# A change to a kernel

A Trainium2 kernel in raw Bass. Each change is traced through the code before it is run; then its result is given, and at the end why.

## The inputs

The reference program's inputs, by name, type and shape:

~~~text
L0_attn_x: float32 [8, 512, 256]
L0_attn_w_dq: float32 [192, 256]
L0_attn_w_uq: float32 [256, 192]
L0_attn_w_dkv: float32 [64, 256]
L0_attn_w_uk: float32 [256, 64]
L0_attn_w_uv: float32 [256, 64]
L0_attn_w_qr: float32 [1024, 192]
L0_attn_w_kr: float32 [1024, 256]
L0_attn_w_out: float32 [256, 256]
L0_ffn_gate_weight: float32 [32, 256]
L0_ffn_gate_up_proj: float32 [32, 192, 256]
L0_ffn_down_proj: float32 [32, 256, 96]
L0_ffn_merge_groups: int32 [32]
L0_ffn_dominant_experts: int32 [8]
L0_c: float32 [8, 256]
L0_wmod: float32 [256, 1536]
~~~

## The kernel

This version passes the check below. Parts that the changes do not touch are left out, as marked.

~~~python
from contextlib import ExitStack
import numpy as np
import concourse.bass as bass
from concourse import mybir
ALU = mybir.AluOpType
ACT = mybir.ActivationFunctionType
AX_X = mybir.AxisListType.X
F32 = mybir.dt.float32
F32R = mybir.dt.float32r
BF16 = mybir.dt.bfloat16
I32 = mybir.dt.int32
P = 128
B, S, E = 8, 512, 256
H, HD, RD = 16, 16, 64
HALF = RD // 2
CQ, CKV = 192, 64
HG = 4
NG = H // HG
DK = RD + HD
TT = S // P
EC = E // P
SCALE = float(1.0 / np.sqrt(DK))
EPS = 1e-5
NX, TOPK, G, FI = 32, 8, 8, 96
FT = G * FI // P
NROPE = 2 * P
NQ = NG * NROPE + H * HD
MASKED = -1.0e30
PT_N = [S - j * P for j in range(TT)]
PT_OFF = [sum(HG * n for n in PT_N[:j]) for j in range(TT)]
PT_COLS = sum(HG * n for n in PT_N)
ST_JOBS = [(0, 0, 1), (0, 1, 1), (0, 2, 1), (0, 3, 1), (1, 0, 1), (1, 1, 1), (1, 2, 1), (1, 3, 1),
           (2, 0, 2), (2, 2, 2), (3, 0, 4)]
NST = len(ST_JOBS)
MAX_JOBS = []
for _h in (0, 2):
    MAX_JOBS += [[(_h, 3)], [(_h, 0), (_h, 2)], [(_h + 1, 3)], [(_h + 1, 0), (_h + 1, 2)], [(_h, 1), (_h + 1, 1)]]
NMAX = len(MAX_JOBS)
MAX_FROM = 4
FULL_RING, PROB_RING, OT_BANKS = 4, 2, 2
FUSE = [(c, at, min(512, NQ - at)) for c in range(EC) for at in range(0, NQ, 512)]
def project_steps(ahead, g, between=()):
    out = [("rope", ahead, g, 0), *between, ("rope", ahead, g, 1)]
    if g % 2 == 0:
        out.append(("content", ahead, g))
    return out + [("heads", ahead, g)]
def attend_steps(g, maxima):
    out, at = [], 0
    for n in range(NST):
        out.append(("score", 0, g, n))
        if n in (7, 9, 10):
            out.append(("value", 0, g, ST_JOBS[n][0] - 1))
        if n >= MAX_FROM:
            take = (len(maxima) * (n - MAX_FROM + 1)) // (NST - MAX_FROM)
            out += maxima[at:take]
            at = take
    return out + [("value", 0, g, TT - 1)]
def all_maxima(ahead, g):
    return [("maxima", ahead, g, i) for i in range(NMAX)]
def setup_steps():
    out = [("stats1", 0), ("mod",), ("gates",), ("norm1", 0), ("turn1", 0, 0), ("turn1", 0, 1)]
    out += [("fuse", i) for i in range(len(FUSE))]
    out += [("latent", 0)] + project_steps(0, 0) + [("values", 0, 0), ("values", 0, 1)]
    return out + all_maxima(0, 0) + project_steps(0, 1) + [("shift", 0, 0), ("split_ffn",)]
def body_steps(last):
    def next_batch(*steps):
        return [] if last else list(steps)
    out = [("loads", 0)] + next_batch(("load_next", 1)) + attend_steps(0, all_maxima(0, 1))
    out += project_steps(0, 2, [("shift", 0, 1)]) + [("attn_out", 0, 0)]
    out += next_batch(("stats1", 1)) + attend_steps(1, all_maxima(0, 2))
    out += project_steps(0, 3, [("shift", 0, 2)]) + [("attn_out", 0, 1)]
    out += next_batch(("norm1", 1)) + attend_steps(2, all_maxima(0, 3)) + [("attn_out", 0, 2)]
    out += next_batch(("turn1", 1, 0), ("turn1", 1, 1)) + [("shift", 0, 3)]
    out += next_batch(("latent", 1), *project_steps(1, 0))
    out += attend_steps(3, next_batch(*all_maxima(1, 0))) + [("attn_out", 0, 3)]
    out += next_batch(("values", 1, 0), ("values", 1, 1), ("rope", 1, 1, 0))
    out += [("mix", 0, 0), ("mix", 0, 1), ("stats2", 0), ("norm2", 0)]
    out += next_batch(("shift", 1, 0), ("rope", 1, 1, 1), ("heads", 1, 1))
    out += [("turn2", 0, 0), ("turn2", 0, 1), ("logits", 0, 0), ("logits", 0, 1), ("top", 0)]
    out += [("gate", 0, 0), ("up", 0, 0), ("gate", 0, 1), ("up", 0, 1), ("turn_w", 0)]
    for k in range(2, FT):
        out += [("weigh", 0, k - 2), ("gate", 0, k), ("up", 0, k)]
    return out + [("weigh", 0, FT - 2), ("weigh", 0, FT - 1), ("down", 0, 0), ("down", 0, 1), ("store", 0)]
def banks_of(step):
    kind = step[0]
    if kind in ("rope", "content"):
        return 2
    return int(kind in ("mod", "gates", "turn1", "turn2", "fuse", "latent", "values", "maxima", "shift", "mix",
                        "logits", "gate", "up", "turn_w", "weigh", "down"))
def ring_places(steps):
    place, n = {}, 0
    for s in steps:
        for i in range(banks_of(s)):
            place[(*s, i) if banks_of(s) > 1 else s] = n
            n += 1
    return place, n
SETUP, FIRST, LAST = setup_steps(), body_steps(False), body_steps(True)
PLACES = {}
for _name, _steps in (("setup", SETUP), ("body", FIRST), ("last", LAST)):
    PLACES[_name] = ring_places(_steps)
NSETUP, NBODY = PLACES["setup"][1], PLACES["body"][1]
assert NBODY % FULL_RING == 0
class Count:
    def __init__(self, sem, per, by=1):
        self.sem, self.per, self.by = sem, per, by
    def at(self, b, ahead, k):
        return b * (self.per * self.by) + (ahead * self.per + k + 1) * self.by
def block_program(nc, x, wu_t, w_dq, wk_t, wdkv_t, wuk_t, wuv_t, wo_p, gw_t, gup_t, dn_t, groups, chosen,
                  c_t, wmod, cos_t, sin_t, out):
    gates_dram = nc.dram_tensor("gates_scratch", [B, 2 * E], F32, kind="Internal").ap()
    ctx = ExitStack()
    with ctx:
        def sb(name, shape, dt=F32):
            return ctx.enter_context(nc.sbuf_tensor(name, shape, dt))
        def sem(name):
            return ctx.enter_context(nc.semaphore(name))
        wq_hi, wq_lo = sb("wq_hi", [P, EC, NQ], F32R), sb("wq_lo", [P, EC, NQ], F32R)
        wk_hi, wk_lo = sb("wk_hi", [P, EC, NG * NROPE], F32R), sb("wk_lo", [P, EC, NG * NROPE], F32R)
        wd_hi, wd_lo = sb("wd_hi", [P, EC, CKV], F32R), sb("wd_lo", [P, EC, CKV], F32R)
        gu_hi, gu_lo = sb("gu_hi", [P, EC, 2 * G * FI], F32R), sb("gu_lo", [P, EC, 2 * G * FI], F32R)
        gw_hi, gw_lo = sb("gw_hi", [P, EC, NX], F32R), sb("gw_lo", [P, EC, NX], F32R)
# ... lines 122 to 131 left out
        xn = sb("xn", [P, TT, E])
        xr = sb("xr", [P, TT, E])
        hf = sb("hf", [P, EC, S])
# ... lines 135 to 138 left out
        rot = sb("rot", [P, 2, 4, S])
        con = sb("con", [P, 2, S])
        qh = sb("qh", [P, 2, HG, S], F32R)
        kh = sb("kh", [P, 2, HG, S], F32R)
        pt = sb("pt", [P, PT_COLS])
        act = pt[:, 0:FT * S].rearrange("p (k s) -> p k s", k=FT)
        on = sb("on", [P, NG, S])
        small = sb("small", [P, 256])
        norm_bc, norm_r = hf[:, 0, :], hf[:, 1, :]
        sum2 = hf[:, 0, :].rearrange("p (t e) -> p t e", t=2)
        th = on[:, 0:2, :]
        wT = sb("wT", [2 * NX, S], F32R)
        mcol = sb("mcol", [P, 2, HG * TT])
        nm = sb("nm", [HG * TT, 2, P])
        stat, mv = small[:, 0:24].rearrange("p (t k) -> p t k", t=TT), small[:, 24:32].rearrange("p (t k) -> p t k", t=TT)
# ... lines 154 to 161 left out
        gid = small[0:2 * NX, 100:101]
        idx_sb = sb("idx_sb", [1, G], I32)
        grp_i = sb("grp_i", [2 * NX, 1], I32)
        gclamp = on[0:B, 2:4, :]
        wmod_st = pt[:, 0:EC * 6 * E].rearrange("p (c n) -> p c n", c=EC)
        wk_st = pt[:, EC * 6 * E:EC * 6 * E + 2 * NG * NROPE].rearrange("p (c n) -> p c n", c=EC)
        gu_st = pt[:, 0:EC * 2 * G * FI].rearrange("p (c n) -> p c n", c=EC)
        rot_flat = rot[:, :, :, :].rearrange("p a b s -> p (a b s)")
        wu_st = rot_flat[:, 0:2 * NQ].rearrange("p (c n) -> p c n", c=2)
        wdq_st = rot_flat[:, 2 * NQ:2 * NQ + 2 * E].rearrange("p (c n) -> p c n", c=2)
        wd_st = rot_flat[:, 3200:3200 + EC * CKV].rearrange("p (c n) -> p c n", c=EC)
        gw_st = rot_flat[:, 3400:3400 + EC * NX].rearrange("p (c n) -> p c n", c=EC)
        gnum = on[:, :, :].rearrange("p a s -> p (a s)")[:, 0:G * FI]
        full = [ctx.enter_context(nc.psum_tensor(f"full{i}", [P, 512], F32)) for i in range(FULL_RING)]
        prob = [ctx.enter_context(nc.psum_tensor(f"prob{i}", [P, 512], F32)) for i in range(PROB_RING)]
        ot = [ctx.enter_context(nc.psum_tensor(f"ot{i}", [P, 512], F32)) for i in range(OT_BANKS)]
# ... lines 178 to 182 left out
        gates_stored = sem("gates_stored")
        stored = Count(sem("stored"), 1, 16)
        NHD = 6
        heads_loaded = [Count(sem(f"heads_loaded{i}"), NG // 2, 16 * NHD) for i in range(2)]
        shift_loaded = [Count(sem(f"shift_loaded{i}"), NG // 2, 16 * HG) for i in range(2)]
        full_sem, prob_sem = sem("full_filled"), sem("prob_filled")
        prob_filled = Count(prob_sem, NG * NST)
        value_added = Count(sem("value_added"), NG * TT)
        stats_read = [Count(sem(f"stats{i}_read"), 1) for i in (1, 2)]
# ... lines 192 to 195 left out
        lo_ready = [Count(sem(f"h{i}_lo_ready"), EC) for i in (1, 2)]
# ... lines 197 to 200 left out
        attn_ready = Count(sem("attn_ready"), NG)
        mix_gated = Count(sem("mix_gated"), 2)
        mix_added = Count(sem("mix_added"), 2)
# ... lines 204 to 215 left out
        inner_ready = Count(sem("inner_ready"), FT)
        down_gated = Count(sem("down_gated"), 2)
        down_added = Count(sem("down_added"), 2)
        dve_setup = sem("dve_setup")
        keys_split, key_ones = sem("keys_split"), sem("key_ones")
# ... lines 221 to 235 left out
        def full_value(b, part, place):
            if part == "setup":
                return place + 1
            return b * NBODY + (NSETUP + place + 1)
        def bank(part, place):
            return full[(place if part == "setup" else NSETUP + place) % FULL_RING]
        def wait_full(e, b, part, step):
            place = PLACES[part][0][step]
            e.wait_ge(full_sem, full_value(b, part, place))
            return bank(part, place)
        def wait(e, count, b, ahead, k):
            v = count.at(b, ahead, k)
            if not isinstance(v, int) or v > 0:
                e.wait_ge(count.sem, v)
        def wait_alone(e, count, b, ahead, k):
            wait(e, count, b, ahead, k)
            e.sem_inc(waits_passed, 1)
# ... lines 253 to 271 left out
        ORDER = {part: sorted(PLACES[part][0], key=PLACES[part][0].get) for part in PLACES}
        SETUP_READ = {("mod",): 2, ("gates",): 4, **{("fuse", i): 6 + i for i in range(6)}}
        def take_bank(e, b, part, step):
            place = PLACES[part][0][step]
            back = place - FULL_RING
            if back >= 0:
                prev, shift = ORDER[part][back], 0
            elif part == "setup":
                prev = None
            elif isinstance(b, int) and b == 0:
                prev, shift = ORDER["setup"][back], 0
            else:
                prev, shift = ORDER["body"][back], -1
            if prev is not None:
                if prev in SETUP_READ:
                    e.wait_ge(dve_setup, SETUP_READ[prev])
                else:
                    count, ahead, k = reader(prev)
                    wait(e, count, b, ahead + shift, k)
            return bank(part, place)
        def parts(program):
            def run(e):
                program(e, 0, "setup", SETUP)
                program(e, 0, "body", FIRST)
                with e.Fori(1, B - 1) as b:
                    program(e, b, "body", FIRST)
                program(e, B - 1, "last", LAST)
            return run
        def head_value(b, ahead, g):
            ahead, g = ahead + g // NG, g % NG
            return g % 2, ahead, g // 2
        def wait_parity(e, counts, b, ahead, g):
            par, ahead, k = head_value(b, ahead, g)
            wait(e, counts[par], b, ahead, k)
        block = ctx.enter_context(nc.Block())
        @block.sync
        def _(sp):
            def x_rows(b, ahead):
                return x[bass.ds(b + ahead, 1), :, :].rearrange("o (t p) e -> p (o t) e", p=P)
# ... lines 311 to 327 left out
            sp.dma_start(idx_sb[:, :], chosen).then_inc(ld_idx, 16)
            sp.wait_ge(ld_idx, 16)
            sp.wait_ge(dve_setup, 4)
            for g in range(G):
                xp = sp.value_load(idx_sb[0:1, g:g + 1], min_val=0, max_val=NX - 1)
                src = gup_t[bass.ds(xp, 1), :, :].rearrange("o (c p) n -> p (o c) n", p=P)
                for half in range(2):
                    at = half * G * FI + g * FI
                    sp.dma_start(gu_st[:, :, at:at + FI], src[:, :, half * FI:(half + 1) * FI]).then_inc(ld_ffn, 16)
                for r in range(0, FI, 32):
                    row = g * FI + r
                    sp.dma_start(dn[row % P:row % P + 32, row // P, :],
                                 dn_t[bass.ds(xp, 1), r:r + 32, :].rearrange("o r e -> (o r) e")).then_inc(ld_ffn, 16)
            sp.dma_start(gates_dram, gclamp[:, 0, :]).then_inc(gates_stored, 16)
            sp.wait_ge(gates_stored, 16)
            sp.wait_ge(key_ones, 1)
            def program(sp, b, part, steps):
                for step in steps:
                    kind, ahead = step[0], step[1] if len(step) > 1 else 0
                    if kind == "heads":
                        g = step[2]
                        par, head_ahead, k = head_value(b, ahead, g)
                        wait_alone(sp, prob_filled, b, ahead, (g - 2) * NST + NST - 1)
                        for t, dst in ((0, kh), (1, qh)):
                            wait_alone(sp, rope_ready, b, ahead, 2 * g + t)
                            wait_alone(sp, con_ready, b, ahead, 2 * (g // 2) + t)
                            for half, slot in ((0, 0), (1, 3)):
                                sp.dma_start(dst[half * HALF:(half + 1) * HALF, par, :, :].bitcast(F32),
                                             rot[:, t, slot, :]).then_inc(heads_loaded[par].sem, 16)
                            row = (g % 2) * HG * HD
                            sp.dma_start(dst[RD:DK, par, :, :].bitcast(F32), con[row:row + HG * HD, t, :])\
                              .then_inc(heads_loaded[par].sem, 16)
                    elif kind == "shift":
                        g = step[2]
                        wait_alone(sp, nm_ready, b, ahead, g)
                        for h in range(HG):
                            sp.dma_start(qh[DK:DK + 1, g % 2, h, :].bitcast(F32).rearrange("o (q t) -> o q t", q=TT),
                                         nm[h * TT:(h + 1) * TT, g % 2, :]).then_inc(shift_loaded[g % 2].sem, 16)
                    elif kind == "loads":
                        wait_alone(sp, stored, b, ahead - 1, 0)
                        wait_alone(sp, down_gated, b, ahead - 1, 1)
                        sp.dma_start(xr[:, :, :], x_rows(b, ahead)).then_inc(res_loaded.sem, 16)
                        sp.dma_start(gate_bc[:, :], gates_dram[bass.ds(b + ahead, 1), :].broadcast_to([P, 2 * E]))\
                          .then_inc(gate_loaded.sem, 16)
                    elif kind == "load_next":
                        if isinstance(b, int) and b == 0:
                            sp.wait_ge(full_sem, full_value(0, "setup", PLACES["setup"][0][("turn1", 0, 1)]))
                        else:
                            sp.wait_ge(full_sem, full_value(b, "body", PLACES["body"][0][("turn2", 0, 1)] - NBODY))
                            sp.sem_inc(waits_passed, 1)
                        sp.dma_start(xn[:, :, :], x_rows(b, ahead)).then_inc(x_loaded.sem, 16)
                    elif kind == "store":
                        wait_alone(sp, down_added, b, ahead, 1)
                        sp.dma_start(out[bass.ds(b + ahead, 1), :, :].rearrange("o (t p) e -> p (o t) e", p=P),
                                     xr[:, :, :]).then_inc(stored.sem, 16)
# ... lines 383 to 385 left out
        def _(pool):
            pool.memset(ident[:, :], 0.0).then_inc(pool_setup, 1)
            pool.memset(mask_qk[:, :], 0.0).then_inc(pool_setup, 1)
            pool.memset(mask_kq[:, :], 0.0).then_inc(pool_setup, 1)
            pool.memset(half_neg[:, :], -0.5)
            pool.memset(vals[:, :, :, :], 1.0)
            pool.wait_ge(pool_setup, 3)
            pool.affine_select(out=ident[:, :], in_=ident[:, :], compare_op=ALU.not_equal, fill=1.0, base=0,
                               pattern=[[-1, P]], channel_multiplier=1).then_inc(pool_setup, 1)
            pool.affine_select(out=mask_qk[:, :], in_=mask_qk[:, :], compare_op=ALU.is_ge, fill=MASKED, base=0,
                               pattern=[[-1, P]], channel_multiplier=1)
            pool.affine_select(out=mask_kq[:, :], in_=mask_kq[:, :], compare_op=ALU.is_ge, fill=MASKED, base=0,
                               pattern=[[1, P]], channel_multiplier=-1)
            pool.iota(gnum.rearrange("p (g i) -> p g i", g=G), pattern=[[1, G], [0, FI]], base=0,
                      channel_multiplier=0, allow_small_or_imprecise_dtypes=True).then_inc(pool_setup, 1)
            pool.wait_ge(pool_setup, 5)
            pool.tensor_copy(ident_b[:, :], ident[:, :]).then_inc(consts_ready, 1)
            def program(pool, b, part, steps):
                for step in steps:
                    kind, ahead = step[0], step[1] if len(step) > 1 else 0
                    if kind in ("norm1", "norm2"):
                        i = int(kind[-1]) - 1
                        wait(pool, var_ready[i], b, ahead, 0)
                        pool.tensor_tensor(rstd, veps, half_neg[:, :], ALU.pow).then_inc(rstd_ready[i].sem, 1)
                    elif kind == "rope":
                        g, t = step[2:]
                        wait(pool, rotated, b, ahead, 2 * g + t)
                        pool.tensor_tensor(rot[:, t, 0, :], rot[:, t, 0, :], rot[:, t, 2, :], ALU.subtract)
                        pool.tensor_tensor(rot[:, t, 3, :], rot[:, t, 3, :], rot[:, t, 1, :], ALU.add)\
                            .then_inc(rope_ready.sem, 1)
            parts(program)(pool)
        @block.scalar
        def _(sc):
# ... lines 419 to 425 left out
            def program(sc, b, part, steps):
                for step in steps:
# ... lines 428 to 433 left out
                    elif kind == "split_ffn":
                        sc.wait_ge(ld_ffn, 16 * 5 * G)
                        for k in range(EC):
                            sc.activation(gu_hi[:, k, :], gu_st[:, k, :], ACT.Copy).then_inc(act_setup, 1)
                        sc.wait_ge(dve_setup, 13)
                    elif kind in ("turn1", "turn2"):
                        i, c = int(kind[-1]) - 1, step[2]
                        if kind == "turn1" and part == "setup" and c == 0:
                            sc.wait_ge(dve_setup, 3)
                        if i == 0:
                            wait(sc, lo_ready[1], b, ahead - 2, c)
                            wait(sc, attn_ready, b, ahead - 1, NG - 2)
                        else:
                            wait(sc, lo_ready[0], b, ahead + 1 if part == "body" else ahead, c)
                            wait(sc, attn_ready, b, ahead, NG - 1)
                        ps = wait_full(sc, b, part, step)
                        sc.activation(hf[:, c, :], ps[:, :], ACT.Identity,
                                      scale=modT[:, 4 * i + 2 + c, bass.ds(b + ahead, 1)],
                                      bias=modT[:, 4 * i + c, bass.ds(b + ahead, 1)]).then_inc(turned[i].sem, 1)
                    elif kind == "latent":
                        wait(sc, vals_ready, b, ahead - 1, 1)
                        ps = wait_full(sc, b, part, step)
                        sc.activation(ckv[:, :], ps[0:CKV, :], ACT.Copy).then_inc(latent_ready.sem, 1)
                    elif kind == "values":
                        i = step[2]
# ... lines 459 to 471 left out
                    elif kind == "shift":
                        g = step[2]
                        par, back, k = head_value(b, ahead - 1, g - 2 + NG)
                        wait(sc, shift_loaded[par], b, back, k)
                        ps = wait_full(sc, b, part, step)
                        sc.activation(nm[:, g % 2, :], ps[0:HG * TT, 0:P], ACT.Copy, scale=-1.0)\
                          .then_inc(nm_ready.sem, 1)
                    elif kind == "score":
                        g, n = step[2:]
                        j, h0, nh = ST_JOBS[n]
                        at, cols = PT_OFF[j] + h0 * PT_N[j], nh * PT_N[j]
                        wait(sc, value_added, b, ahead, (g - 1) * TT + j)
                        wait(sc, prob_filled, b, ahead, g * NST + n)
                        sc.activation(pt[:, at:at + cols], prob[(g * NST + n) % PROB_RING][:, 0:cols], ACT.Exp,
                                      scale=SCALE).then_inc(exp_ready.sem, 1)
# ... lines 487 to 500 left out
        def _(ve):
            chained = [0]
            def chain(instruction):
                chained[0] += 1
                instruction.then_inc(setup_chain, 1)
                ve.wait_ge(setup_chain, chained[0])
            ve.memset(kh[64:96, :, :, :].bitcast(F32), 1.0).then_inc(key_ones, 1)
            ve.wait_ge(act_setup, 1)
            chain(ve.scalar_tensor_tensor(scT[:, :, :], scT[:, :, :], 1.0, ct[:, :, :], ALU.add, ALU.mult))
            ve.tensor_scalar(scT[:, :, :], scT[:, :, :], 0.5, None, ALU.mult).then_inc(dve_setup, 1)
            ve.wait_ge(act_setup, 5)
            ve.tensor_tensor(wd_lo[:, :, :], wd_st, wd_hi[:, :, :], ALU.subtract)
            for k in range(EC):
                ve.tensor_tensor(wk_lo[:, k, :], wk_st[:, k, :], wk_hi[:, k, :], ALU.subtract)
            ve.tensor_tensor(gw_lo[:, :, :], gw_st, gw_hi[:, :, :], ALU.subtract).then_inc(keys_split, 1)
            def program(ve, b, part, steps):
                for step in steps:
# ... lines 518 to 540 left out
                    elif kind == "fuse":
# ... lines 542 to 545 left out
                        ve.tensor_tensor(wq_lo[:, ec, c0:c0 + n], ps[:, 0:n], wq_hi[:, ec, c0:c0 + n],
                                         ALU.subtract).then_inc(dve_setup, 1)
                    elif kind == "split_ffn":
                        for k in range(EC):
                            ve.wait_ge(act_setup, 12 + k)
                            ve.tensor_tensor(gu_lo[:, k, :], gu_st[:, k, :], gu_hi[:, k, :], ALU.subtract)\
                              .then_inc(dve_setup, 1)
                    elif kind in ("stats1", "stats2"):
                        i = int(kind[-1]) - 1
                        src = xr if i else xn
                        if i:
                            wait_alone(ve, mix_added, b, ahead, 1)
                        else:
                            wait_alone(ve, x_loaded, b, ahead, 0)
                        for t in range(TT):
                            last = ve.bn_stats(stat[:, t, :], src[:, t, :])
                        last.then_inc(stats_read[i].sem, 1)
                        wait_alone(ve, stats_read[i], b, ahead, 0)
                        for t in range(TT):
                            last = ve.bn_aggr(mv[:, t, :], stat[:, t, :])
                        last.then_inc(aggregated[i].sem, 1)
                        wait(ve, aggregated[i], b, ahead, 0)
                        ve.tensor_scalar(veps, mv[:, :, 1], EPS, None, ALU.add).then_inc(var_ready[i].sem, 1)
                    elif kind in ("norm1", "norm2"):
                        i = int(kind[-1]) - 1
# ... lines 571 to 576 left out
                    elif kind in ("turn1", "turn2"):
                        i, c = int(kind[-1]) - 1, step[2]
                        hi, lo = ((h1_hi, h1_lo), (h2_hi, h2_lo))[i]
                        wait(ve, turned[i], b, ahead, c)
                        ve.tensor_copy(hi[:, c, :], hf[:, c, :]).then_inc(hi_ready[i].sem, 1)
                        wait(ve, hi_ready[i], b, ahead, c)
                        ve.tensor_tensor(lo[:, c, :], hf[:, c, :], hi[:, c, :], ALU.subtract)\
                          .then_inc(lo_ready[i].sem, 1)
                    elif kind == "rope":
                        g, t = step[2:]
                        if part == "setup" and t == 0:
                            ve.wait_ge(ld_tab, 32)
                        wait_parity(ve, heads_loaded, b, ahead - 1, g - 1 + NG)
                        first = wait_full(ve, b, part, (*step, 0))
                        ve.tensor_tensor(rot[:, t, 0, :], first[:, :], cos_sb[:, :], ALU.mult)
                        ve.tensor_tensor(rot[:, t, 1, :], first[:, :], sin_sb[:, :], ALU.mult)
                        second = wait_full(ve, b, part, (*step, 1))
                        ve.tensor_tensor(rot[:, t, 2, :], second[:, :], sin_sb[:, :], ALU.mult)
                        ve.tensor_tensor(rot[:, t, 3, :], second[:, :], cos_sb[:, :], ALU.mult)\
                          .then_inc(rotated.sem, 1)
# ... lines 597 to 622 left out
                    elif kind == "mix":
# ... lines 624 to 631 left out
                        wait(ve, mix_gated, b, ahead, i)
                        ve.tensor_tensor(xr[:, 2 * i:2 * i + 2, :], xr[:, 2 * i:2 * i + 2, :], sum2[:, :, :], ALU.add)\
                          .then_inc(mix_added.sem, 1)
                        wait(ve, mix_added, b, ahead, i)
                    elif kind == "logits":
                        i = step[2]
                        ps = wait_full(ve, b, part, step)
# ... lines 639 to 686 left out
                    elif kind == "down":
# ... lines 688 to 693 left out
                        ve.tensor_tensor(xr[:, 2 * i:2 * i + 2, :], xr[:, 2 * i:2 * i + 2, :], sum2[:, :, :], ALU.add)\
                          .then_inc(down_added.sem, 1)
                        wait(ve, down_added, b, ahead, i)
            parts(program)(ve)
        @block.tensor
        def _(pe):
            def three(ps, whi, wlo, xhi, xlo):
                for c in range(EC):
                    pe.matmul(ps, wlo(c), xhi(c), start=c == 0, stop=False)
                    pe.matmul(ps, whi(c), xlo(c), start=False, stop=False)
                    last = pe.matmul(ps, whi(c), xhi(c), start=False, stop=c == EC - 1)
                return last
            def columns(hi, lo, c0, n):
                return (lambda c: hi[:, c, c0:c0 + n]), (lambda c: lo[:, c, c0:c0 + n])
            rows1 = (lambda c: h1_hi[:, c, :]), (lambda c: h1_lo[:, c, :])
            rows2 = (lambda c: h2_hi[:, c, :]), (lambda c: h2_lo[:, c, :])
            def program(pe, b, part, steps):
                for step in steps:
# ... lines 712 to 740 left out
                    elif kind in ("turn1", "turn2"):
# ... lines 742 to 746 left out
                        for t in range(TT):
                            last = pe.transpose(ps[:, t * P:(t + 1) * P], xn[:, t, c * P:(c + 1) * P], ident[:, :])
                        last.then_inc(full_sem, 1)
                    elif kind == "latent":
                        if part == "setup":
                            pe.wait_ge(keys_split, 1)
                            pe.wait_ge(ld_small, 16 * 5)
                        wait(pe, lo_ready[0], b, ahead, EC - 1)
                        ps = take_bank(pe, b, part, step)
                        three(ps[0:CKV, :], *columns(wd_hi, wd_lo, 0, CKV), *rows1).then_inc(full_sem, 1)
                    elif kind == "rope":
                        g, t = step[2:]
                        hi, lo = ((wk_hi, wk_lo), (wq_hi, wq_lo))[t]
                        if part == "setup" and t == 1:
                            pe.wait_ge(dve_setup, 11)
                        for half in range(2):
                            ps = take_bank(pe, b, part, (*step, half))
# ... lines 764 to 800 left out
                    elif kind == "score":
# ... lines 802 to 808 left out
                        wait(pe, exp_ready, b, ahead, g * NST + n - PROB_RING)
                        for i in range(nh):
                            h, at = h0 + i, i * PT_N[j]
                            pe.matmul(ps[:, at:at + PT_N[j]], kh[0:DK + 1, par, h, j * P:(j + 1) * P].bitcast(F32),
                                      qh[0:DK + 1, par, h, j * P:S].bitcast(F32), start=True, stop=False)
                            last = pe.matmul(ps[:, at:at + P], ident_b[:, :], mask_kq[:, :], start=False, stop=True)
                        last.then_inc(prob_sem, 1)
                    elif kind == "value":
                        g, j = step[2:]
                        if j == 0:
                            wait(pe, vals_ready, b, ahead, 1)
                            wait(pe, attn_ready, b, ahead, g - OT_BANKS)
                        jobs = [n for n in range(NST) if ST_JOBS[n][0] == j]
                        wait(pe, exp_ready, b, ahead, g * NST + jobs[-1])
                        o = ot[g % OT_BANKS]
                        for h in range(HG):
                            at = PT_OFF[j] + h * PT_N[j]
                            last = pe.matmul(o[32 * h:32 * h + 32, j * P:S], vals[:, j, HG * g + h, :],
                                             pt[:, at:at + PT_N[j]], start=j == 0, stop=j == TT - 1)
                        last.then_inc(value_added.sem, 1)
                    elif kind == "mix":
                        i = step[2]
                        wait(pe, attn_ready, b, ahead, NG - 1)
                        ps = take_bank(pe, b, part, step)
                        for t in range(2):
                            tok = (2 * i + t) * P
                            for g in range(NG):
                                last = pe.matmul(ps[:, t * E:(t + 1) * E], on[:, g, tok:tok + P], wo[:, g, :],
                                                 start=g == 0, stop=g == NG - 1)
                        last.then_inc(full_sem, 1)
                    elif kind == "logits":
                        i = step[2]
                        wait(pe, lo_ready[1], b, ahead, EC - 1)
                        ps = take_bank(pe, b, part, step)
                        for t in range(2):
                            tok = (2 * i + t) * P
                            last = three(ps[:, t * NX:(t + 1) * NX],
                                         lambda c: h2_hi[:, c, tok:tok + P], lambda c: h2_lo[:, c, tok:tok + P],
                                         lambda c: gw_hi[:, c, :], lambda c: gw_lo[:, c, :])
                        last.then_inc(full_sem, 1)
                    elif kind in ("gate", "up"):
                        k = step[2]
                        if isinstance(b, int) and b == 0 and kind == "gate" and k == 0:
                            pe.wait_ge(dve_setup, 13)
                        ps = take_bank(pe, b, part, step)
                        at = (kind == "up") * G * FI + k * P
# ... lines 855 to 861 left out
                    elif kind == "weigh":
# ... lines 863 to 865 left out
                        pe.matmul(ps[:, :], spread[:, k * P:(k + 1) * P], wT[:, :], start=True, stop=True)\
                          .then_inc(full_sem, 1)
                    elif kind == "down":
                        i = step[2]
                        wait(pe, inner_ready, b, ahead, FT - 1)
                        ps = take_bank(pe, b, part, step)
                        for t in range(2):
                            tok = (2 * i + t) * P
                            for k in range(FT):
                                last = pe.matmul(ps[:, t * E:(t + 1) * E], act[:, k, tok:tok + P], dn[:, k, :],
                                                 start=k == 0, stop=k == FT - 1)
                        last.then_inc(full_sem, 1)
            parts(program)(pe)
_OUT = (B, S, E)
def kernel(L0_attn_x, L0_attn_w_dq, L0_attn_w_uq, L0_attn_w_dkv, L0_attn_w_uk, L0_attn_w_uv, L0_attn_w_qr,
# ... lines 881 to 884 left out
    def rope_rows(w):
        w = np.asarray(w)
        return w.reshape(NG, HG, 2, HALF, w.shape[1]).transpose(0, 2, 3, 1, 4).reshape(NG * NROPE, w.shape[1])
    def content_rows(w):
        w = np.asarray(w)
        return w.reshape(NG, HG, HD, w.shape[1]).transpose(0, 2, 1, 3).reshape(H * HD, w.shape[1])
# ... lines 891 to 914 left out
    for name, a in data.items():
        a = np.ascontiguousarray(a)
        arrays[f"{name}_dram"] = a
        args.append(nc.dram_tensor(f"{name}_dram", a.shape, mybir.dt.from_np(a.dtype), kind="ExternalInput").ap())
    out = nc.dram_tensor("out_dram", _OUT, F32, kind="ExternalOutput").ap()
# ... lines 920 to 923 left out
~~~

## The check

Each version is built for the chip and then run in the instruction-level simulator with its race detector on. The run must end, and the outputs must be finite and agree with the reference within bounds. A version can fail by a data race, a semaphore race, a deadlock, NaN or inf, wrong values, a read of memory that it has not written, or a refusal by the build. The simulator fills memory that was never written with NaN and refuses most reads of bytes that still belong to an earlier tile. The race detector takes semaphore waits and drains, with what follows from them, as order. Queue order serves between TensorE's matmuls and transposes, except in the row-tile case below; on another engine it does not order a compute instruction's write after an earlier compute instruction's read, whatever the distance. It also counts as data races, when nothing orders them, two engines on one PSUM bank and 32-partition quadrant, reads included; two matmuls from different row tiles of one tiling mode into one bank and quadrant; and two Pool instructions in which different Q7 cores both read or both write the same 16 partitions, the cores being counted from each operand's start partition. A wait on an engine's compute instruction covers its earlier compute instructions. Most reads of SBUF or PSUM bytes last written under another tensor's name are refused, padding included.

## Change 1, to the kernel above

~~~diff
--- before.py
+++ after.py
@@ -27,8 +27,8 @@
 NQ = NG * NROPE + H * HD
 MASKED = -1.0e30
 PT_N = [S - j * P for j in range(TT)]
-PT_OFF = [sum(HG * n for n in PT_N[:j]) for j in range(TT)]
-PT_COLS = sum(HG * n for n in PT_N)
+PT_OFF = [(j % 2) * HG * PT_N[0] for j in range(TT)]
+PT_COLS = HG * (PT_N[0] + PT_N[1])
 ST_JOBS = [(0, 0, 1), (0, 1, 1), (0, 2, 1), (0, 3, 1), (1, 0, 1), (1, 1, 1), (1, 2, 1), (1, 3, 1),
            (2, 0, 2), (2, 2, 2), (3, 0, 4)]
 NST = len(ST_JOBS)
@@ -36,11 +36,11 @@
 for _h in (0, 2):
     MAX_JOBS += [[(_h, 3)], [(_h, 0), (_h, 2)], [(_h + 1, 3)], [(_h + 1, 0), (_h + 1, 2)], [(_h, 1), (_h + 1, 1)]]
 NMAX = len(MAX_JOBS)
-MAX_FROM = 4
+MAX_FROM = 5
 FULL_RING, PROB_RING, OT_BANKS = 4, 2, 2
 FUSE = [(c, at, min(512, NQ - at)) for c in range(EC) for at in range(0, NQ, 512)]
 def project_steps(ahead, g, between=()):
-    out = [("rope", ahead, g, 0), *between, ("rope", ahead, g, 1)]
+    out = [("rope", ahead, g, 0), ("rotate", ahead, g, 0), *between, ("rope", ahead, g, 1), ("rotate", ahead, g, 1)]
     if g % 2 == 0:
         out.append(("content", ahead, g))
     return out + [("heads", ahead, g)]
@@ -69,18 +69,19 @@
     out += project_steps(0, 2, [("shift", 0, 1)]) + [("attn_out", 0, 0)]
     out += next_batch(("stats1", 1)) + attend_steps(1, all_maxima(0, 2))
     out += project_steps(0, 3, [("shift", 0, 2)]) + [("attn_out", 0, 1)]
-    out += next_batch(("norm1", 1)) + attend_steps(2, all_maxima(0, 3)) + [("attn_out", 0, 2)]
+    out += next_batch(("norm1", 1)) + attend_steps(2, all_maxima(0, 3))
     out += next_batch(("turn1", 1, 0), ("turn1", 1, 1)) + [("shift", 0, 3)]
-    out += next_batch(("latent", 1), *project_steps(1, 0))
+    out += next_batch(("latent", 1), *project_steps(1, 0)) + [("attn_out", 0, 2)]
     out += attend_steps(3, next_batch(*all_maxima(1, 0))) + [("attn_out", 0, 3)]
-    out += next_batch(("values", 1, 0), ("values", 1, 1), ("rope", 1, 1, 0))
+    out += next_batch(("values", 1, 0), ("values", 1, 1), ("rope", 1, 1, 0), ("rotate", 1, 1, 0))
     out += [("mix", 0, 0), ("mix", 0, 1), ("stats2", 0), ("norm2", 0)]
-    out += next_batch(("shift", 1, 0), ("rope", 1, 1, 1), ("heads", 1, 1))
-    out += [("turn2", 0, 0), ("turn2", 0, 1), ("logits", 0, 0), ("logits", 0, 1), ("top", 0)]
-    out += [("gate", 0, 0), ("up", 0, 0), ("gate", 0, 1), ("up", 0, 1), ("turn_w", 0)]
-    for k in range(2, FT):
-        out += [("weigh", 0, k - 2), ("gate", 0, k), ("up", 0, k)]
-    return out + [("weigh", 0, FT - 2), ("weigh", 0, FT - 1), ("down", 0, 0), ("down", 0, 1), ("store", 0)]
+    out += next_batch(("shift", 1, 0), ("rope", 1, 1, 1))
+    out += [("turn2", 0, 0), ("turn2", 0, 1)] + next_batch(("rotate", 1, 1, 1), ("heads", 1, 1))
+    out += [("logits", 0, 0), ("logits", 0, 1), ("top", 0)]
+    out += [("gate", 0, 0), ("up", 0, 0), ("gate", 0, 1), ("up", 0, 1), ("turn_w", 0), ("gate", 0, 2), ("up", 0, 2)]
+    for k in range(3, FT):
+        out += [("weigh", 0, k - 3), ("gate", 0, k), ("up", 0, k)]
+    return out + [("weigh", 0, k) for k in range(FT - 3, FT)] + [("down", 0, 0), ("down", 0, 1), ("store", 0)]
 def banks_of(step):
     kind = step[0]
     if kind in ("rope", "content"):
@@ -144,7 +145,7 @@
         act = pt[:, 0:FT * S].rearrange("p (k s) -> p k s", k=FT)
         on = sb("on", [P, NG, S])
         small = sb("small", [P, 256])
-        norm_bc, norm_r = hf[:, 0, :], hf[:, 1, :]
+        norm_bc, norm_r = sb("norm_bc", [P, S])[:, :], sb("norm_r", [P, S])[:, :]
         sum2 = hf[:, 0, :].rearrange("p (t e) -> p t e", t=2)
         th = on[:, 0:2, :]
         wT = sb("wT", [2 * NX, S], F32R)
@@ -162,16 +163,16 @@
         gid = small[0:2 * NX, 100:101]
         idx_sb = sb("idx_sb", [1, G], I32)
         grp_i = sb("grp_i", [2 * NX, 1], I32)
-        gclamp = on[0:B, 2:4, :]
+        gclamp = rot[0:B, 1, 2:4, :]
         wmod_st = pt[:, 0:EC * 6 * E].rearrange("p (c n) -> p c n", c=EC)
-        wk_st = pt[:, EC * 6 * E:EC * 6 * E + 2 * NG * NROPE].rearrange("p (c n) -> p c n", c=EC)
+        wk_st = on[:, :, :].rearrange("p g s -> p (g s)").rearrange("p (c n) -> p c n", c=EC)
         gu_st = pt[:, 0:EC * 2 * G * FI].rearrange("p (c n) -> p c n", c=EC)
         rot_flat = rot[:, :, :, :].rearrange("p a b s -> p (a b s)")
         wu_st = rot_flat[:, 0:2 * NQ].rearrange("p (c n) -> p c n", c=2)
         wdq_st = rot_flat[:, 2 * NQ:2 * NQ + 2 * E].rearrange("p (c n) -> p c n", c=2)
         wd_st = rot_flat[:, 3200:3200 + EC * CKV].rearrange("p (c n) -> p c n", c=EC)
         gw_st = rot_flat[:, 3400:3400 + EC * NX].rearrange("p (c n) -> p c n", c=EC)
-        gnum = on[:, :, :].rearrange("p a s -> p (a s)")[:, 0:G * FI]
+        gnum = hf[:, :, :].rearrange("p a s -> p (a s)")[:, 0:G * FI]
         full = [ctx.enter_context(nc.psum_tensor(f"full{i}", [P, 512], F32)) for i in range(FULL_RING)]
         prob = [ctx.enter_context(nc.psum_tensor(f"prob{i}", [P, 512], F32)) for i in range(PROB_RING)]
         ot = [ctx.enter_context(nc.psum_tensor(f"ot{i}", [P, 512], F32)) for i in range(OT_BANKS)]
@@ -328,6 +329,7 @@
             sp.dma_start(idx_sb[:, :], chosen).then_inc(ld_idx, 16)
             sp.wait_ge(ld_idx, 16)
             sp.wait_ge(dve_setup, 4)
+            sp.dma_start(gates_dram, gclamp[:, 0, :]).then_inc(gates_stored, 16)
             for g in range(G):
                 xp = sp.value_load(idx_sb[0:1, g:g + 1], min_val=0, max_val=NX - 1)
                 src = gup_t[bass.ds(xp, 1), :, :].rearrange("o (c p) n -> p (o c) n", p=P)
@@ -338,7 +340,6 @@
                     row = g * FI + r
                     sp.dma_start(dn[row % P:row % P + 32, row // P, :],
                                  dn_t[bass.ds(xp, 1), r:r + 32, :].rearrange("o r e -> (o r) e")).then_inc(ld_ffn, 16)
-            sp.dma_start(gates_dram, gclamp[:, 0, :]).then_inc(gates_stored, 16)
             sp.wait_ge(gates_stored, 16)
             sp.wait_ge(key_ones, 1)
             def program(sp, b, part, steps):
@@ -407,7 +408,7 @@
                         i = int(kind[-1]) - 1
                         wait(pool, var_ready[i], b, ahead, 0)
                         pool.tensor_tensor(rstd, veps, half_neg[:, :], ALU.pow).then_inc(rstd_ready[i].sem, 1)
-                    elif kind == "rope":
+                    elif kind == "rotate":
                         g, t = step[2:]
                         wait(pool, rotated, b, ahead, 2 * g + t)
                         pool.tensor_tensor(rot[:, t, 0, :], rot[:, t, 0, :], rot[:, t, 2, :], ALU.subtract)
@@ -439,13 +440,11 @@
                     elif kind in ("turn1", "turn2"):
                         i, c = int(kind[-1]) - 1, step[2]
                         if kind == "turn1" and part == "setup" and c == 0:
-                            sc.wait_ge(dve_setup, 3)
+                            sc.wait_ge(dve_setup, 5)
                         if i == 0:
-                            wait(sc, lo_ready[1], b, ahead - 2, c)
-                            wait(sc, attn_ready, b, ahead - 1, NG - 2)
+                            wait(sc, down_added, b, ahead - 2, 1)
                         else:
-                            wait(sc, lo_ready[0], b, ahead + 1 if part == "body" else ahead, c)
-                            wait(sc, attn_ready, b, ahead, NG - 1)
+                            wait(sc, mix_added, b, ahead, 1)
                         ps = wait_full(sc, b, part, step)
                         sc.activation(hf[:, c, :], ps[:, :], ACT.Identity,
                                       scale=modT[:, 4 * i + 2 + c, bass.ds(b + ahead, 1)],
@@ -480,7 +479,7 @@
                         g, n = step[2:]
                         j, h0, nh = ST_JOBS[n]
                         at, cols = PT_OFF[j] + h0 * PT_N[j], nh * PT_N[j]
-                        wait(sc, value_added, b, ahead, (g - 1) * TT + j)
+                        wait(sc, value_added, b, ahead, g * TT + j - 2)
                         wait(sc, prob_filled, b, ahead, g * NST + n)
                         sc.activation(pt[:, at:at + cols], prob[(g * NST + n) % PROB_RING][:, 0:cols], ACT.Exp,
                                       scale=SCALE).then_inc(exp_ready.sem, 1)
@@ -504,7 +503,8 @@
                 chained[0] += 1
                 instruction.then_inc(setup_chain, 1)
                 ve.wait_ge(setup_chain, chained[0])
-            ve.memset(kh[64:96, :, :, :].bitcast(F32), 1.0).then_inc(key_ones, 1)
+            ve.memset(kh[64:P, :, :, :].bitcast(F32), 1.0)
+            ve.memset(qh[64:P, :, :, :].bitcast(F32), 0.0).then_inc(key_ones, 1)
             ve.wait_ge(act_setup, 1)
             chain(ve.scalar_tensor_tensor(scT[:, :, :], scT[:, :, :], 1.0, ct[:, :, :], ALU.add, ALU.mult))
             ve.tensor_scalar(scT[:, :, :], scT[:, :, :], 0.5, None, ALU.mult).then_inc(dve_setup, 1)
@@ -552,14 +552,11 @@
                               .then_inc(dve_setup, 1)
                     elif kind in ("stats1", "stats2"):
                         i = int(kind[-1]) - 1
-                        src = xr if i else xn
-                        if i:
-                            wait_alone(ve, mix_added, b, ahead, 1)
-                        else:
+                        if i == 0:
                             wait_alone(ve, x_loaded, b, ahead, 0)
-                        for t in range(TT):
-                            last = ve.bn_stats(stat[:, t, :], src[:, t, :])
-                        last.then_inc(stats_read[i].sem, 1)
+                            for t in range(TT):
+                                last = ve.bn_stats(stat[:, t, :], xn[:, t, :])
+                            last.then_inc(stats_read[i].sem, 1)
                         wait_alone(ve, stats_read[i], b, ahead, 0)
                         for t in range(TT):
                             last = ve.bn_aggr(mv[:, t, :], stat[:, t, :])
@@ -582,15 +579,17 @@
                         wait(ve, hi_ready[i], b, ahead, c)
                         ve.tensor_tensor(lo[:, c, :], hf[:, c, :], hi[:, c, :], ALU.subtract)\
                           .then_inc(lo_ready[i].sem, 1)
-                    elif kind == "rope":
+                    elif kind == "rotate":
                         g, t = step[2:]
                         if part == "setup" and t == 0:
                             ve.wait_ge(ld_tab, 32)
+                        if part == "setup" and t == 1:
+                            ve.wait_ge(gates_stored, 16)
                         wait_parity(ve, heads_loaded, b, ahead - 1, g - 1 + NG)
-                        first = wait_full(ve, b, part, (*step, 0))
+                        first = wait_full(ve, b, part, ("rope", *step[1:], 0))
                         ve.tensor_tensor(rot[:, t, 0, :], first[:, :], cos_sb[:, :], ALU.mult)
                         ve.tensor_tensor(rot[:, t, 1, :], first[:, :], sin_sb[:, :], ALU.mult)
-                        second = wait_full(ve, b, part, (*step, 1))
+                        second = wait_full(ve, b, part, ("rope", *step[1:], 1))
                         ve.tensor_tensor(rot[:, t, 2, :], second[:, :], sin_sb[:, :], ALU.mult)
                         ve.tensor_tensor(rot[:, t, 3, :], second[:, :], cos_sb[:, :], ALU.mult)\
                           .then_inc(rotated.sem, 1)
@@ -632,7 +631,11 @@
                         wait(ve, mix_gated, b, ahead, i)
                         ve.tensor_tensor(xr[:, 2 * i:2 * i + 2, :], xr[:, 2 * i:2 * i + 2, :], sum2[:, :, :], ALU.add)\
                           .then_inc(mix_added.sem, 1)
-                        wait(ve, mix_added, b, ahead, i)
+                        wait_alone(ve, mix_added, b, ahead, i)
+                        for t in (2 * i, 2 * i + 1):
+                            last = ve.bn_stats(stat[:, t, :], xr[:, t, :])
+                        if i == 1:
+                            last.then_inc(stats_read[1].sem, 1)
                     elif kind == "logits":
                         i = step[2]
                         ps = wait_full(ve, b, part, step)
@@ -697,8 +700,9 @@
             parts(program)(ve)
         @block.tensor
         def _(pe):
-            def three(ps, whi, wlo, xhi, xlo):
+            def three(ps, whi, wlo, xhi, xlo, ready=lambda c: None):
                 for c in range(EC):
+                    ready(c)
                     pe.matmul(ps, wlo(c), xhi(c), start=c == 0, stop=False)
                     pe.matmul(ps, whi(c), xlo(c), start=False, stop=False)
                     last = pe.matmul(ps, whi(c), xhi(c), start=False, stop=c == EC - 1)
@@ -751,9 +755,9 @@
                         if part == "setup":
                             pe.wait_ge(keys_split, 1)
                             pe.wait_ge(ld_small, 16 * 5)
-                        wait(pe, lo_ready[0], b, ahead, EC - 1)
-                        ps = take_bank(pe, b, part, step)
-                        three(ps[0:CKV, :], *columns(wd_hi, wd_lo, 0, CKV), *rows1).then_inc(full_sem, 1)
+                        ps = take_bank(pe, b, part, step)
+                        three(ps[0:CKV, :], *columns(wd_hi, wd_lo, 0, CKV), *rows1,
+                              ready=lambda c: wait(pe, lo_ready[0], b, ahead, c)).then_inc(full_sem, 1)
                     elif kind == "rope":
                         g, t = step[2:]
                         hi, lo = ((wk_hi, wk_lo), (wq_hi, wq_lo))[t]
@@ -809,8 +813,8 @@
                         wait(pe, exp_ready, b, ahead, g * NST + n - PROB_RING)
                         for i in range(nh):
                             h, at = h0 + i, i * PT_N[j]
-                            pe.matmul(ps[:, at:at + PT_N[j]], kh[0:DK + 1, par, h, j * P:(j + 1) * P].bitcast(F32),
-                                      qh[0:DK + 1, par, h, j * P:S].bitcast(F32), start=True, stop=False)
+                            pe.matmul(ps[:, at:at + PT_N[j]], kh[:, par, h, j * P:(j + 1) * P].bitcast(F32),
+                                      qh[:, par, h, j * P:S].bitcast(F32), start=True, stop=False)
                             last = pe.matmul(ps[:, at:at + P], ident_b[:, :], mask_kq[:, :], start=False, stop=True)
                         last.then_inc(prob_sem, 1)
                     elif kind == "value":
@@ -828,23 +832,24 @@
                         last.then_inc(value_added.sem, 1)
                     elif kind == "mix":
                         i = step[2]
-                        wait(pe, attn_ready, b, ahead, NG - 1)
                         ps = take_bank(pe, b, part, step)
                         for t in range(2):
                             tok = (2 * i + t) * P
                             for g in range(NG):
+                                if i == 0 and t == 0:
+                                    wait(pe, attn_ready, b, ahead, g)
                                 last = pe.matmul(ps[:, t * E:(t + 1) * E], on[:, g, tok:tok + P], wo[:, g, :],
                                                  start=g == 0, stop=g == NG - 1)
                         last.then_inc(full_sem, 1)
                     elif kind == "logits":
                         i = step[2]
-                        wait(pe, lo_ready[1], b, ahead, EC - 1)
                         ps = take_bank(pe, b, part, step)
                         for t in range(2):
                             tok = (2 * i + t) * P
                             last = three(ps[:, t * NX:(t + 1) * NX],
                                          lambda c: h2_hi[:, c, tok:tok + P], lambda c: h2_lo[:, c, tok:tok + P],
-                                         lambda c: gw_hi[:, c, :], lambda c: gw_lo[:, c, :])
+                                         lambda c: gw_hi[:, c, :], lambda c: gw_lo[:, c, :],
+                                         ready=lambda c: wait(pe, lo_ready[1], b, ahead, c))
                         last.then_inc(full_sem, 1)
                     elif kind in ("gate", "up"):
                         k = step[2]
@@ -867,11 +872,12 @@
                           .then_inc(full_sem, 1)
                     elif kind == "down":
                         i = step[2]
-                        wait(pe, inner_ready, b, ahead, FT - 1)
                         ps = take_bank(pe, b, part, step)
                         for t in range(2):
                             tok = (2 * i + t) * P
                             for k in range(FT):
+                                if i == 0 and t == 0:
+                                    wait(pe, inner_ready, b, ahead, k)
                                 last = pe.matmul(ps[:, t * E:(t + 1) * E], act[:, k, tok:tok + P], dn[:, k, :],
                                                  start=k == 0, stop=k == FT - 1)
                         last.then_inc(full_sem, 1)
~~~

### Trace

1. The diff in order.
 - PT_OFF/PT_COLS: `pt` becomes two alternating regions of 2048 and 1536 columns.
 - MAX_FROM 5; a "rotate" step split from "rope"; `attn_out` 2 later; rotate/heads (1,1) after turn2; weigh lags by 3.
 - norm_bc/norm_r get their own SBUF tensors.
 - gclamp moves to `rot`, wk_st to `on`, gnum to `hf`.
 - The gates_dram DMA comes earlier.
 - Pool and DVE run under "rotate", and DVE waits on gates_stored.
 - turn1/turn2 ACT waits change (dve_setup 5, down_added, mix_added).
 - The exp wait on value_added becomes g*TT+j-2.
 - kh and qh are memset on partitions 64..127; score contracts all 128.
 - bn_stats for LayerNorm 2 moves into mix.
 - PE waits become per chunk in latent, logits, mix and down.

2. Sizes. PT_OFF = 0, 2048, 0, 2048 and PT_COLS = 4*(512+384) = 3584. act needs 6*512 = 3072, wmod_st 2*6*256 = 3072, gu_st 2*2*768 = 3072: all fit. wk_st needs 2048 columns, exactly `on`; gnum needs 768 of hf's 1024. `pt` loses 1536 columns (6144 B) and the norm tensors add 4096 B, so SBUF use falls.

3. Is a `pt` region overwritten before its reader finishes? Exp j=0 of group g waits on index g*4-2, which is value j=2 of g-1. j=1 waits on g*4-1 (value 3 of g-1), j=2 on value 0 of g, j=3 on value 1 of g. Each is the last reader of the shared region. For b=0, g=0, j=0 the count is -1 and is skipped: nothing earlier there but gu_st, behind `sc.wait_ge(dve_setup, 13)`. For batch b it is 16b-1, correct.

4. Can that wait deadlock? PE issues value 0 after score 7, value 1 after score 9 and value 2 after score 10. Exp 8 needs value 0, which needs only exp 3. Score 10 needs exp 8; exp 10 needs value 1, which needs exp 7. No cycle. With MAX_FROM 5, n=10 gives take = 10*6//6 = 10, so all maxima are placed.

5. act against exp in the next batch: exp waits on prob_filled from a score issued after down on PE, and down waited on inner_ready 0..5 in its first tile. The skill's tensor engine page states that matmuls complete in program order, so down's reads have finished.

6. gclamp is rot flat 3072..4096 on partitions 0..7, overlapping wd_st (3200..3328) and gw_st (3400..3464). Can it overwrite staging still being read? ACT's reads precede act_setup 5, which DVE awaits. DVE's subtractions precede stats1, whose `wait_alone(ve, stats_read[i], ...)` on a later DVE instruction covers them; mod and gates follow in SETUP. SP reads gclamp after dve_setup 4. `rotate` t=1 overwrites rot[:,1] after gates_stored 16; t=0 touches only columns 0..2047. wu_st and wdq_st are released by rope matmuls that follow the fuse matmuls on PE.

7. gnum in hf: the Pool iota writes it, and ACT's first turn1 write now waits for dve_setup 5. Fuse i counts 6+i, so count 5 falls before the fuses; its instruction, presumably the reader of gnum, lies in left-out `program` lines. Could count 5 come after turn1 on DVE, hanging ACT? The printed turn1 branch has no dve_setup increment, and fuse shows one per step, which accounts for 6..11 by itself. That points to an earlier place, though left-out lines keep it from being fully settled. wk_st in `on` is read by ACT and DVE during setup, long before attn_out writes it.

8. hf reuse. turn1 in body b with ahead=1: down_added.at(b,-1,1) = 2b, so the down of b-1 is complete, and with it all earlier DVE reads of sum2 and hf. For b=0 the value is 0 and skipped; the setup reads by DVE precede dve_setup 13, which ACT awaited. turn2 waits for mix_added 2b+2, after the turn1 lo reads and the sum2 adds. Norm scratch no longer lives in hf, so the dropped attn_ready waits have no remaining object there. DVE's sum2 write in mix follows a PE result issued after latent, which waited for lo_ready 0 and 1.

9. Wider score operands: rows 81..127 of kh are 1 and of qh are 0, so they add zero. Rows 64..80 are overwritten by DMA after SP's `key_ones` wait; key_ones is on the second memset and covers the first. PE's path to the memset runs through the loads SP issues later. The values are finite, and row 80 of qh still receives the shift. Partition start 64 with 64 rows is the same start as before.

10. Ring after the rotate split: rope (1,1,1) takes two banks, turn2 the next two, and logits 0 then needs rope's first bank back. DVE does rotate before logits, and turn2 on DVE depends only on ACT. turn2's own banks wait on mix 1 and shift, both earlier. No cycle. `rotate` has no bank, so NBODY is unchanged, and the ("rope", *step[1:], 0) key matches ring_places.

11. attn_out 2 delayed past project (1,0): value of g=3 needs attn_ready of g=1 only, heads (1,0) needs group 2's scores, and rotate needs heads (0,3). None depends on attn_out 2. The left-out DVE body of attn_out decides norm_bc coverage; it cannot be checked here.

12. Weigh lag 3: gate 2 and up 2 now precede weigh 0. Does weigh consume the two-slot `th`? If so, gate 2 would overwrite slot 0 or hang. The gate/up/weigh lines are left out (`program`). act has a slot per k and the weights exist only after turn_w, which suits up writing act and weigh scaling it. On the bank side, gate 3 needs the bank four places back, turn_w's successor chain, whose steps come earlier in every order.

13. Statistics in mix: each bn_stats pair follows the wait on its own mix_added. stat's earlier reader bn_aggr was awaited through aggregated. stats_read[1] is incremented once, by the later pair, and covers the first.

14. Per-chunk waits: mix waits on attn_ready g before reading on[:, g], down on inner_ready k before act[:, k], latent and logits on lo_ready c before chunk c. Later tiles reuse waits already passed. Moving take_bank ahead reverses no producer.

15. Weighing: no printed line yields a fault. The riskiest new access is the alternating `pt` region, closed by `wait(sc, value_added, b, ahead, g * TT + j - 2)`. Residual risk sits in unseen lines: th's lifetime, the place of dve_setup 5, and norm scratch coverage. The forecast is a pass.

Verdict before the run: it passes the check (chance of passing: 79 in 100).

### Result

The version passed the check.

## Why change 1 passed

A near version failed with a data race:

~~~text
RaceCondition: Single-core race (core 0)
WRITE(rot) without proper synchronization with prior op READ(rot) that updates gates_stored to 16, but this WRITE only waited on gates_stored >= 0. The prior op is SDMA packets on HWDGE queue of SP (qSPDynamicHW) engines 0,1,2,3,4,5,6,7 (#58 on engine 0).
Prior Instruction I-344 :  SP DMACopy out=[dt.float32@gates_scratch_set:[[512, 8], [1, 512]]] in=[dt.float32@rot_set+3072:[[4096, 8], [1, 512]]] queue=qSPDynamicHW mode=Copy oob_is_err=True cce_op=AluOpType.bypass single_packet=False ant_dge_precooked=True  update:S[gates_stored]+=16
[cut]
~~~

From that version to this one:

~~~diff
--- before.py
+++ after.py
@@ -330,4 +330,5 @@
             sp.wait_ge(ld_idx, 16)
             sp.wait_ge(dve_setup, 4)
+            sp.dma_start(gates_dram, gclamp[:, 0, :]).then_inc(gates_stored, 16)
             for g in range(G):
                 xp = sp.value_load(idx_sb[0:1, g:g + 1], min_val=0, max_val=NX - 1)
@@ -340,5 +341,4 @@
                     sp.dma_start(dn[row % P:row % P + 32, row // P, :],
                                  dn_t[bass.ds(xp, 1), r:r + 32, :].rearrange("o r e -> (o r) e")).then_inc(ld_ffn, 16)
-            sp.dma_start(gates_dram, gclamp[:, 0, :]).then_inc(gates_stored, 16)
             sp.wait_ge(gates_stored, 16)
             sp.wait_ge(key_ones, 1)
@@ -441,5 +441,5 @@
                         i, c = int(kind[-1]) - 1, step[2]
                         if kind == "turn1" and part == "setup" and c == 0:
-                            sc.wait_ge(dve_setup, 3)
+                            sc.wait_ge(dve_setup, 5)
                         if i == 0:
                             wait(sc, down_added, b, ahead - 2, 1)
@@ -584,4 +584,6 @@
                         if part == "setup" and t == 0:
                             ve.wait_ge(ld_tab, 32)
+                        if part == "setup" and t == 1:
+                            ve.wait_ge(gates_stored, 16)
                         wait_parity(ve, heads_loaded, b, ahead - 1, g - 1 + NG)
                         first = wait_full(ve, b, part, ("rope", *step[1:], 0))
~~~

The easiest place to break was `gclamp = rot[0:B, 1, 2:4, :]`. Its first half, `gclamp[:, 0, :]`, is rot columns 3072 to 3583 on 8 partitions, and it is the source of the DMA to `gates_dram`. The rotate step with t=1 writes the same columns with `rot[:, t, 2, :]`. Both versions signal the DMA with `gates_stored`; the difference that orders this write is DVE's `ve.wait_ge(gates_stored, 16)`.

The near version lacks that line. Its message shows the read, `in=[dt.float32@rot_set+3072`, and a write that had only waited for `gates_stored >= 0`. The writer is cut off; it is likely that DVE multiply. SP's own wait there orders what SP issues next, not DVE's rotate, which runs before heads.

In the kernel before the change the source was in `on`. Its later writer there, attn_out, depends on scores, hence on heads DMAs that SP issues after its own `gates_stored` wait.

The near version also queued the DMA after 40 loads (8 groups of 5); this version issues it right after `sp.wait_ge(dve_setup, 4)`. That move alone orders nothing. The third changed line, ACT's wait for `dve_setup` 5 in place of 3, stands before ACT's write of `hf` and does not concern `rot`. The wait adds no cycle: DVE reaches count 4 at gates, before rotate.

The deciding rule, from the message and the check, is that another engine's write must be ordered, by semaphore waits or drains and what follows from them, after the DMA that reads its bytes.

On a chip. No chip run of this version is shown, and a pass in the simulator leaves that open.

The trace in hindsight. The forecast was right. Step 6 decided it, with `rotate` t=1 after gates_stored 16; step 15 ranked `pt` above it.

False steps:
- Step 3, "nothing earlier there but gu_st": `wmod_st` also lies in pt columns 0 to 3071.
- Step 4, value 0 "needs only exp 3": it also waits on vals_ready and attn_ready g-2; no cycle results.
- Step 9, "Rows 64..80 are overwritten by DMA": for kh only 64 to 79 are; row 80 keeps 1.0.
- Step 12, "turn_w's successor chain": four places before gate 3 is turn_w itself.

Steps 7, 11 and 12 rested on left-out lines; the pass settles their doubts for the simulator only.

To carry over. When a DMA's source buffer is moved onto scratch that another engine rewrites, check that this engine's next write to those bytes waits, directly or through a chain, for the DMA's completion semaphore; a wait on the issuing queue alone does not cover it.
